# A change to a kernel

A Trainium2 kernel in raw Bass. Each change is traced through the code before it is run; then its result is given, and at the end why.

## The inputs

From the reference program:

~~~python
kernel_name = 'mk_decoder_preln_d2_seqx_r4_7f8960'
~~~

The reference program's inputs, by name, type and shape:

~~~text
x: float32 [16, 512, 256]
ctx_1024: float32 [16, 64, 256]
fside_BxSxS2_0: float32 [16, 512, 64]
mask_BxSxS2_bf1: bool [16, 512, 64]
mask_BxSxS2_ik1: int32 [16, 512, 64]
L0_attn_norm_w: float32 [256]
L0_attn_A_w: float32 [256, 256]
L0_attn_A_b: float32 [256]
L0_attn_B_w: float32 [256, 256]
L0_attn_C_w: float32 [256, 256]
L0_attn_D_w: float32 [256, 256]
L0_attn_out_w: float32 [256, 256]
L0_attn_out_b: float32 [256]
L0_xattn_Wq: float32 [256, 256]
L0_xattn_bq: float32 [256]
L0_xattn_Wk: float32 [256, 256]
L0_xattn_bk: float32 [256]
L0_xattn_Wv: float32 [256, 256]
L0_xattn_bv: float32 [256]
L0_xattn_Wo: float32 [256, 256]
L0_xattn_bo: float32 [256]
L0_ffn_W: float32 [256, 256]
L0_ffn_b: float32 [256]
L0_ffn_V_r: float32 [256, 32]
L0_ffn_C: float32 [256, 32]
L1_attn_W_ih: float32 [80, 256]
L1_attn_W_hh: float32 [80, 20]
L1_attn_b_ih: float32 [80]
L1_attn_b_hh: float32 [80]
L1_attn_W_mu: float32 [3, 20]
L1_attn_b_mu: float32 [3]
L1_attn_W_sig: float32 [1, 20]
L1_attn_b_sig: float32 [1]
L1_xattn_wq_k: float32 [256, 256]
L1_xattn_wq_b: float32 [256]
L1_xattn_wk_k: float32 [256, 256]
L1_xattn_wk_b: float32 [256]
L1_xattn_wv_k: float32 [256, 256]
L1_xattn_wv_b: float32 [256]
L1_xattn_wo_k: float32 [256, 256]
L1_xattn_wo_b: float32 [256]
L1_ffn_w_router: float32 [8, 256]
L1_ffn_w_fc: float32 [8, 128, 256]
L1_ffn_w_proj: float32 [8, 256, 128]
~~~

## The kernel

This version passes the check below. Parts that the changes do not touch are left out, as marked.

~~~python
from contextlib import ExitStack
import concourse.bass as bass
from concourse import mybir
ALU = mybir.AluOpType
ACT = mybir.ActivationFunctionType
F32 = mybir.dt.float32
BF16 = mybir.dt.bfloat16
AX_X = mybir.AxisListType.X
P = 128
B, S, D = 16, 512, 256
SK, H = 64, 16
GB = 4
NC_, NG = S // P, B // GB
NT = GB * P
NH = D // P
NP = H // 2
HD = D // H
PE_ = 20
NE = 8
STEPS = P // NG
EPS = 1e-5
FMAX = 3.4028234663852886e38
VW = 2 * HD + 2
LAYER0_UNITS = (12, 4)
def bodies(stage):
    return NG // 2 if stage < 2 else NG
def lane_unit(lane, stage, r):
    if stage < 2:
        return 0, stage, 2 * r + lane, 2 * stage + r, 2 * stage + r
    if lane == 0:
        return 0, stage, r, NG * (stage - 1) + r, NG * (stage - 1) + r
    return 1, stage - 2, r, NG * (stage - 2) + r, NG * (stage - 2) + LAYER0_UNITS[1] + r
def chunks_done(lane, c):
    return 2 * min(c + 1, 2) + (NG * max(c - 1, 0) if lane == 0 else 0)
LANES = [[lane_unit(lane, stage, r) for stage in range(NC_ + 2) if lane or stage < NC_ for r in range(bodies(stage))]
         for lane in range(2)]
class LayerNorm:
    def __init__(self, lane, sb, sem):
        name, self.first = f"ln{lane}", LAYER0_UNITS[lane]
        self.stats, self.mv = sb(f"{name}_stats", [P, GB, 6]), sb(f"{name}_mv", [P, GB, 2])
        self.ve, self.rstd = sb(f"{name}_ve", [P, 2, GB]), sb(f"{name}_rstd", [P, 2, GB])
        self.tmp = sb(f"{name}_tmp", [P, 4, GB])
        self.small, self.inv, self.normed = sem(f"{name}_small"), sem(f"{name}_inv"), sem(f"{name}_normed")
        self.turned, self.landed = sem(f"{name}_turned"), sem(f"{name}_landed")
    def before(self, layer, n, k):
        return 4 * n + k if layer == 0 else 4 * self.first + 2 * n + k - 4
    def before_small(self, layer, n, k):
        return 26 * n + (0, 11, 16, 21)[k] if layer == 0 else 26 * self.first + 10 * n + 5 * (k - 4)
    def before_roots(self, layer, n, k):
        return 5 * n + (0, 2, 3, 4)[k] if layer == 0 else 5 * self.first + 2 * n + k - 4
class Scan:
    def __init__(self, lane, sem):
        self.x_load, self.base_ready, self.p_ready = sem(f"x_load{lane}"), sem(f"base_ready{lane}"), sem(f"p_ready{lane}")
        self.t_act, self.u_ready, self.a_ready = sem(f"t_act{lane}"), sem(f"u_ready{lane}"), sem(f"a_ready{lane}")
        self.s_carry, self.c_ready, self.s_scan = sem(f"s_carry{lane}"), sem(f"c_ready{lane}"), sem(f"s_scan{lane}")
        self.g_ready, self.y_ready, self.x1_ready = sem(f"g_ready{lane}"), sem(f"y_ready{lane}"), sem(f"x1_ready{lane}")
        self.f_proj, self.f_base, self.x3_ready = sem(f"f_proj{lane}"), sem(f"f_base{lane}"), sem(f"x3_ready{lane}")
        self.xg_pe, self.xg_ready = sem(f"xg_pe{lane}"), sem(f"xg_ready{lane}")
        self.x3_store, self.xln_store = sem(f"x3_store{lane}"), sem(f"xln_store{lane}")
class Attention:
    def __init__(self, name, sem):
        self.q, self.q_ready, self.kbd = sem(f"{name}_q"), sem(f"{name}_q_ready"), sem(f"{name}_kbd")
        self.scores, self.masked, self.top = sem(f"{name}_scores"), sem(f"{name}_masked"), sem(f"{name}_top")
        self.shifted, self.exped, self.summed = sem(f"{name}_shifted"), sem(f"{name}_exped"), sem(f"{name}_summed")
        self.gated, self.turned, self.exT = sem(f"{name}_gated"), sem(f"{name}_turned"), sem(f"{name}_exT")
        self.pv, self.inv, self.o = sem(f"{name}_pv"), sem(f"{name}_inv"), sem(f"{name}_o")
        self.o_turned, self.oT, self.proj = sem(f"{name}_o_turned"), sem(f"{name}_oT"), sem(f"{name}_proj")
        self.base, self.done, self.v_load = sem(f"{name}_base"), sem(f"{name}_done"), sem(f"{name}_v_load")
        self.m_load, self.neg = sem(f"{name}_m_load"), sem(f"{name}_neg")
class Tiles:
    def __init__(self, name, sb):
        self.xres, self.xnat = sb(f"{name}_xres", [P, GB, D]), sb(f"{name}_xnat", [P, GB, D])
        self.xT, self.qT = sb(f"{name}_xT", [P, NH, NT]), sb(f"{name}_qT", [P, NH, NT])
        self.kg = sb(f"{name}_kg", [P, NH, GB, SK])
        self.kbd = [sb(f"{name}_kbd{i}", [P, NH, NE, SK]) for i in range(2)]
        self.vg = sb(f"{name}_vg", [P, GB, NP * VW])
        self.scratch = sb(f"{name}_scratch", [P, 3 * NH * GB * (P + 1)])
        self.ex = [self.scratch[:, i * H * SK:(i + 1) * H * SK].rearrange("p (a k) -> p a k", a=H) for i in range(2)]
        self.exT = self.scratch[:, 2 * H * SK:3 * H * SK].rearrange("p (j a t) -> p j a t", j=2, a=4)
        self.mx, self.sums, self.rs = sb(f"{name}_mx", [P, 4, NE]), sb(f"{name}_sums", [P, 4, NE]), sb(f"{name}_rs", [P, 4, NE])
        self.neg = sb(f"{name}_neg", [P, GB, SK])
def positive(value):
    return not (isinstance(value, int) and value <= 0)
def norm_steps(k, after, rms=False):
    steps = [("dve", "stat", 2 * k + h, 0.9, after[h:h + 1]) for h in range(2)]
    steps += [("pool", "root", k, 1.0, [("stat", 2 * k + 1)])]
    if rms:
        steps += [("dve", "rms", 0, 0.6, [("root", k)]), ("pool", "root", 9, 1.0, [("rms", 0)])]
    steps += [("dve", "norm", 2 * k + h, 0.65, [("root", 9 if rms else k)]) for h in range(2)]
    steps += [("pe", "turn", 2 * k + h, 0.45, [("norm", 2 * k + h)]) for h in range(2)]
    steps += [("act", "land", 2 * k + h, 0.5, [("turn", 2 * k + 1)]) for h in range(2)]
    return steps
def attention_steps(l, k):
    steps = [("pe", "query", h, 1.7, [("land", 2 * k + 1)]) for h in range(2)]
    steps += [("act", "qland", h, 0.6, [("query", h)]) for h in range(2)]
    steps += [("dve", "neg", 0, 0.2, [])]
    for u in range(2 * GB):
        steps += [
            ("pool", "keys", u, 1.0, [("score", u - 4)]),
            ("pe", "score", u, 0.85, [("qland", u % 2), ("keys", u), ("mask", u - 2)]),
            ("dve", "mask", u, 0.6, [("score", u), ("neg", 0), ("pturn", u - 4)]),
            ("dve", "max", u, 0.6, [("mask", u)]),
            ("pool", "shift", u, 1.0, [("max", u)]),
            ("act", "exp", u, 0.5, [("shift", u)])]
        if l == 1:
            steps += [("dve", "sums", u, 0.85, [("exp", u), ("o", u - 4)]), ("pool", "gate", u, 1.22, [("sums", u)])]
        steps += [
            ("pe", "pturn", u, 0.45, [("gate" if l else "exp", u), ("pland" if l else "o", u - 1)]),
            ("act", "pland", u, 0.5, [("pturn", u), ("pv", u - 2)]),
            ("pe", "pv", u, 0.8, [("pland", u), ("o", u - 1)]),
            ("dve", "o", u, 0.2 if l else 0.45, [("pv", u)] + ([("sums", u)] if l else []))]
    steps += [("pool", "orow", 0, 2.3, [("shift", 7)])]
    steps += [("pe", "oturn", h, 0.45, [("o", 4 * h + 3), ("mask", 7)]) for h in range(2)]
    steps += [("act", "oland", h, 0.5, [("oturn", 1)]) for h in range(2)]
    steps += [("pe", "proj", h, 1.75, [("oland", 1)]) for h in range(2)]
    steps += [("dve", "add", h, 0.65, [("proj", h), ("orow", 0)]) for h in range(2)]
    return steps
def layer0_steps():
    steps = norm_steps(0, [], rms=True)
    steps += [("dve", "base", 0, 1.4, [("rms", 0)]), ("pool", "brow", 0, 2.3, [("base", 0)]),
              ("sp", "loadx", 0, 0.1, [("base", 0), ("norm", 1)]), ("dve", "carryin", 0, 0.3, [])]
    before = [[], [], [], [("tanh", 0)], [("u", 0)], [("tanh", 1)], [("tanh", 2)], [("tanh", 3)]]
    for m in range(NH):
        for j in range(4):
            steps += [("pe", "product", 4 * m + j, 1.7, [("land", 1)] + before[4 * m + j])]
            if j != 1:
                steps += [("act", "tanh", 3 * m + max(j - 1, 0), 0.5, [("product", 4 * m + j)])]
        steps += [("dve", "u", m, 0.65, [("tanh", 3 * m), ("product", 4 * m + 1)]), ("dve", "a", m, 0.4, [("tanh", 3 * m + 1)])]
    steps += [("dve", "scan", 0, 1.15, [("a", 1), ("u", 1), ("carryin", 0)]), ("dve", "gated", 0, 1.3, [("scan", 0), ("tanh", 5)])]
    steps += [("pe", "out", h, 1.75, [("gated", 0)]) for h in range(2)]
    steps += [("dve", "x1", h, 0.65, [("out", h), ("brow", 0)]) for h in range(2)]
    steps += norm_steps(1, [("x1", 0), ("x1", 1)]) + attention_steps(0, 1)
    steps += [("sp", "loadc", 0, 0.1, [("pv", 7)])]
    steps += norm_steps(2, [("add", 0), ("add", 1)])
    steps += [("pool", "frow", 0, 2.3, [("norm", 5)])]
    steps += [("pe", "ffn", h, 1.75, [("land", 5)]) for h in range(2)]
    steps += [("dve", "x3", h, 0.65, [("ffn", h), ("frow", 0)]) for h in range(2)]
    steps += norm_steps(3, [("x3", 0), ("x3", 1)])
    steps += [("sp", "store", 0, 0.1, [("norm", 7)]),
              ("pe", "gatein", 0, 1.7, [("land", 7)]), ("act", "gatein", 1, 0.6, [("gatein", 0)])]
    return steps
def layer1_steps(c):
    steps = [("sp", "loadx3", 0, 0.1, []), ("pe", "rows", 0, 0.85, []), ("act", "rows", 1, 0.5, [("rows", 0)]),
             ("dve", "rows", 2, 3.3, [("rows", 0)]), ("dve", "rows", 3, 2.3, [("rows", 2), ("rows", 1)])]
    for i in range(c + 1):
        steps += [
            ("pe", "pos", i, 0.85, [("rows", 3), ("square", i - 1)]),
            ("act", "square", i, 0.5, [("pos", i), ("ctx", i - 2)]),
            ("act", "weight", i, 0.55, [("square", i)]),
            ("pool", "weight2", i, 1.25 if i < c else 2.6, [("weight", i)]),
            ("pe", "ctx", i, 2.6, [("weight2", i)])]
        if i >= 2:
            steps += [("sp", "history", i, 0.1, [("ctx", i - 2)])]
    steps += [("dve", "size", 0, 0.1, [("ctx", c)]), ("pool", "root", 8, 1.0, [("size", 0)])]
    steps += [("dve", "x4", h, 0.85, [("root", 8)]) for h in range(2)]
    steps += [("sp", "history", 9, 0.1, [("ctx", c)])]
    steps += norm_steps(4, [("x4", 0), ("x4", 1)]) + attention_steps(1, 4)
    steps += [("sp", "loadc", 0, 0.1, [("gate", 7), ("pv", 7)])]
    steps += norm_steps(5, [("add", 0), ("add", 1)])
    steps += [("pe", "router", 0, 2.4, [("land", 11)]), ("dve", "router", 1, 0.4, [("router", 0)]),
              ("act", "router", 2, 0.15, [("router", 1)]), ("dve", "router", 3, 0.5, [("router", 2)]),
              ("pe", "router", 4, 0.5, [("router", 3)]), ("act", "router", 5, 0.5, [("router", 4)])]
    for e in range(NE):
        steps += [
            ("pe", "hidden", e, 1.7, [("router", 5), ("kept", e - 2)]),
            ("act", "relu", e, 0.5, [("hidden", e), ("squared", e - 2)]),
            ("dve", "leaky", e, 0.65, [("relu", e)]),
            ("pe", "select", e, 0.25, [("leaky", e)]),
            ("dve", "kept", e, 0.65, [("select", e)]),
            ("act", "squared", e, 0.55, [("kept", e), ("expert", e - 2)]),
            ("pe", "expert", e, 1.75, [("squared", e)])]
    steps += [("dve", "x6", h, 0.65, [("expert", NE - 1)]) for h in range(2)]
    steps += [("sp", "store", 0, 0.1, [("x6", 1)])]
    return steps
def lstm_steps(count):
    steps = [("pool", "slots", k, 0.55, [("gates", 8 * k - 13)]) for k in range(count // 8)]
    for s in range(count):
        steps += [("pe", "gates", s, 0.15, [("state", s - 1), ("slots", s // 8)]), ("act", "tanh", s, 0.15, [("gates", s)]),
                  ("dve", "cell", s, 0.35, [("tanh", s)]), ("act", "tcell", s, 0.15, [("cell", s)]),
                  ("dve", "state", s, 0.35 if s % 8 < 7 else 0.75, [("tcell", s)])]
    return steps
HOPS = {"pe": 0.22, "act": 0.2, "dve": 0.18, "pool": 0.1, "sp": 0.2}
PACE = {0: (0.0, 4.0, 0.4), 1: (96.0, 16.0, 0.6), 2: (120.0, 0.0, 0.3), 3: (136.0, 0.0, 0.25), 4: (124.0, -22.0, 0.15),
        5: (0.0, 0.0, 0.15)}
HALVED = ("product", "query", "out", "proj", "ffn", "hidden", "expert", "gated", "base")
IDLE, FILL, WARM = 0.3, 0.9, (0, 4, 5)
def planned(stage):
    recurrence, (spread, lead, window) = P // bodies(stage), PACE[stage]
    streams = {0: layer0_steps() if stage < NC_ else [], 1: layer1_steps(stage - 2) if stage >= 2 else layer0_steps(),
               2: lstm_steps(recurrence) if 1 <= stage <= NC_ else []}
    steps, after, last = {}, {}, {}
    for stream, found in streams.items():
        for engine, family, index, takes, needs in found:
            needs = [(stream, x[0], 2 * x[1] + 1 if x[0] in HALVED else x[1]) for x in needs if x[1] >= 0]
            halves = 2 if family in HALVED else 1
            for index in range(halves * index, halves * index + halves):
                key = (stream, family, index)
                if (stream, engine, family) in last:
                    needs = needs + [last[stream, engine, family]]
                last[stream, engine, family] = key
                steps[key] = (engine, takes / halves, needs)
    for key, (_, _, needs) in steps.items():
        for x in needs:
            after.setdefault(x, []).append(key)
    rest = {}
    def remaining(key):
        if key not in rest:
            rest[key] = steps[key][1] + HOPS[steps[key][0]] + max([remaining(x) for x in after.get(key, [])], default=0.0)
        return rest[key]
    start, end, free, order = {}, {}, {}, []
    waiting = set(steps)
    while waiting:
        best = None
        for key in waiting:
            engine, takes, needs = steps[key]
            if any(x in waiting for x in needs):
                continue
            ready = max([end[x] + (HOPS[steps[x][0]] if steps[x][0] != engine else 0.1) for x in needs], default=0.0)
            rank = remaining(key) + lead * key[0]
            if key[0] == 2:
                ready = max(ready, spread * key[2] / recurrence) if key[1] == "gates" else ready
                rank += 1000.0
            begin = max(ready, free.get(engine, 0.0))
            offer = (round(begin / window), -rank, begin, key)
            if best is None or offer < best:
                best = offer
        key = best[3]
        engine, takes, _ = steps[key]
        start[key], end[key] = best[2], best[2] + takes
        free[engine] = end[key]
        waiting.remove(key)
        order.append((engine, *key))
    kept, last = [], 0.0
    for who, *key in order:
        key = tuple(key)
        if who == "pe":
            gap = start[key] - last
            if gap > IDLE and stage in WARM:
                kept += [("pe", 3, "warm", i) for i in range(int(gap * FILL / 0.22))]
            last = end[key]
        kept.append((who, *key))
    return kept
PLANS = {stage: planned(stage) for stage in range(6)}
def positions(c, g):
    return sum(range(1, c + 1)) * NG + (c + 1) * g
def run_stages(engine, name, step, lstm_step):
    def body(stage, r):
        for who, stream, family, index in PLANS[stage]:
            if who == name and stream == 2:
                c, per_body = stage - 1, P // bodies(stage)
                lstm_step(family, index, c, per_body * r, P * c + per_body * r, P * c // 8 + per_body // 8 * r)
            elif who == name and family == "warm":
                step(0, stage, family, index, 0, 0, 0, 0)
            elif who == name:
                layer, c, g, n, m = lane_unit(stream, stage, r)
                step(stream, layer, family, index, c, g, n, m)
    for stage in range(NC_ + 2):
        first = 1 if stage <= 2 else 0
        if first:
            body(stage, 0)
        with engine.Fori(first, bodies(stage)) as r:
            body(stage, r)
def decoder_program(nc, a, out):
    ctx = ExitStack()
    with ctx:
        def sb(name, shape, dt=F32):
            return ctx.enter_context(nc.sbuf_tensor(name, shape, dt))
        def ps(name, shape, dt=F32):
            return ctx.enter_context(nc.psum_tensor(name, shape, dt))
        def sem(name):
            return ctx.enter_context(nc.semaphore(name))
        x3_dram = nc.dram_tensor("x3_dram", [B, S, D], F32, kind="Internal").ap()
        xln_dram = nc.dram_tensor("xln_dram", [B, S, D], F32, kind="Internal").ap()
        k_dram = nc.dram_tensor("k_dram", [2, P, NH, B, SK], F32, kind="Internal").ap()
        v_dram = nc.dram_tensor("v_dram", [2, B, P, NP * VW], F32, kind="Internal").ap()
        ident = sb("ident", [P, P])
        tri = sb("tri", [P, P])
        headmask = sb("headmask", [P, NE])
        rank = sb("rank", [P, NE])
        neghalf = sb("neghalf", [P, GB])
        sel = sb("sel", [NE, NE, P], BF16)
        posl = sb("posl", [64, NC_, P])
        jrow = sb("jrow", [1, 2, S])
        wA = sb("wA", [P, NH, D])
# ... lines 285 to 307 left out
        R = sb("R", [P, B, 3 * P])
# ... lines 309 to 339 left out
        KT = [tiles[l].scratch[:, 0:NH * B * SK].rearrange("p (h b k) -> p h b k", h=NH, b=B) for l in range(2)]
        p0 = ps("p0", [P, 3 * NT])
        p1 = ps("p1", [P, 4 * NT])
# ... lines 343 to 357 left out
        l_in, l_pe, l_tanh, l_u, l_c, l_tc, l_h, l_t, l_out = (
            sem(n) for n in ("l_in", "l_pe", "l_tanh", "l_u", "l_c", "l_tc", "l_h", "l_t", "l_out"))
        x3_load, z_pe, z_small, z_exp, u_rows, pos_pe, pos_sq, pos_w, pos_m, pos_w2, ctx_pe, n_a, n_b, x4_ready = (
            sem(n) for n in ("x3_load", "z_pe", "z_small", "z_exp", "u_rows",
                             "pos_pe", "pos_sq", "pos_w", "pos_m", "pos_w2", "ctx_pe", "n_a", "n_b", "x4_ready"))
        r_pe, r_small, r_exp, r_oh, oh_pe, oh_ev, fc_pe, sel_pe, fc_relu, fc_sum, fc_mask, fc_sq, moe_pe, x6_ready, o_store = (
            sem(n) for n in ("r_pe", "r_small", "r_exp", "r_oh", "oh_pe", "oh_ev", "fc_pe", "sel_pe",
                             "fc_relu", "fc_sum", "fc_mask", "fc_sq", "moe_pe", "x6_ready", "o_store"))
        halves = lambda w: w.rearrange("(h p) n -> p h n", p=P)
        unit = lambda t, c, g: t[bass.ds(GB * g, GB), c * P:(c + 1) * P, :].rearrange("b t d -> t b d")
        NLOAD = 0
# ... lines 369 to 399 left out
        NLOAD = 16 * (len(loads) + len(late_loads))
        block = ctx.enter_context(nc.Block())
        @block.sync
        def _(sp):
# ... lines 404 to 420 left out
            def load_x(lane, c, g, n):
                l0 = scans[lane]
                if n:
                    sp.wait_ge(l0.base_ready, n)
                    sp.wait_ge(ln[lane].normed, 2 * ln[lane].before(0, n, 0) - 6)
                sp.dma_start(xin[lane], unit(a["x"], c, g)).then_inc(l0.x_load, 16)
            def load_context(lane, layer, c, g, m):
                t, w = at[lane], tiles[lane]
                if m:
                    sp.wait_ge(t.kbd, 2 * GB * m)
                    sp.wait_ge(t.pv, 2 * GB * m)
                    sp.wait_ge(t.neg, m)
                    if layer == 1 and m > LAYER0_UNITS[lane]:
                        sp.wait_ge(t.gated, 2 * GB * (m - LAYER0_UNITS[lane]))
                sp.dma_start(w.vg[:, :, :], v_dram[layer, bass.ds(GB * g, GB), :, :].rearrange("b p n -> p b n")
                             ).then_inc(t.v_load, 16)
                sp.dma_start(w.kg[:, :, :, :], k_dram[layer, :, :, bass.ds(GB * g, GB), :]).then_inc(t.m_load, 16)
                if layer == 0:
                    sp.dma_start(mask8[lane][:, :, :], unit(a["mask0"], c, g)).then_inc(t.m_load, 16)
                else:
                    sp.dma_start(mask32[:, :, :], unit(a["mask1"], c, g)).then_inc(t.m_load, 16)
                    sp.dma_start(gp[:, :, :], unit(a["fside"], c, g)).then_inc(t.m_load, 16)
            def load_history(i, c, g, n):
                used = positions(c, g) + (i - 1 if i >= 2 else 0)
                for lane in range(2):
                    sp.wait_ge(scans[lane].xln_store, 16 * chunks_done(lane, c))
                if n == 0:
                    sp.wait_ge(scans[1].base_ready, LAYER0_UNITS[1])
                    sp.wait_ge(ln[1].normed, 2 * ln[1].before(1, 0, 4))
                if positive(used):
                    sp.wait_ge(ctx_pe, used)
                sp.dma_start(xln[:, i % 2, :, :], unit(xln_dram, i, g)).then_inc(xln_load[i % 2], 16)
            def sp_step(lane, layer, family, index, c, g, n, m):
                l0 = scans[lane]
                later = LANES[lane][m + 1] if m + 1 < len(LANES[lane]) else None
                if family == "store" and layer == 0:
                    sp.wait_ge(ln[lane].normed, 2 * ln[lane].before(0, n, 4))
                    sp.dma_start(unit(xln_dram, c, g), tiles[lane].xnat[:, :, :]).then_inc(l0.xln_store, 16)
                    sp.dma_start(unit(x3_dram, c, g), tiles[lane].xres[:, :, :]).then_inc(l0.x3_store, 16)
                elif family == "store":
                    sp.wait_ge(x6_ready, 2 * n + 2)
                    sp.dma_start(unit(out, c, g), tiles[1].xres[:, :, :]).then_inc(o_store, 16)
                elif family == "loadx3":
                    if positive(n):
                        sp.wait_ge(o_store, 16 * n)
                    for k in range(2):
                        sp.wait_ge(scans[k].x3_store, 16 * (LAYER0_UNITS[k] if k else chunks_done(k, c)))
                    sp.dma_start(tiles[1].xres[:, :, :], unit(x3_dram, c, g)).then_inc(x3_load, 16)
                elif family == "history" and index < NC_:
                    load_history(index, c, g, n)
                elif later is None:
                    return
                elif family == "loadx" and later[0] == 0:
                    load_x(lane, *later[1:4])
                elif family == "loadc":
                    load_context(lane, later[0], later[1], later[2], m + 1)
                else:
                    for i in range(min(2, later[1] + 1)):
                        load_history(i, *later[1:4])
            for lane in range(2):
                load_x(lane, 0, lane, 0)
                load_context(lane, 0, 0, lane, 0)
            for stage in range(NC_ + 2):
                for r in range(bodies(stage)):
                    for who, lane, family, index in PLANS[stage]:
                        if who == "sp":
                            layer, c, g, n, m = lane_unit(lane, stage, r)
                            sp_step(lane, layer, family, index, c, g, n, m)
            sp.wait_ge(o_store, 16 * NC_ * NG)
        @block.tensor
        def _(pe):
            pe.wait_ge(w_load, NLOAD)
            for h in range(NH):
                i = pe.matmul(banks[0][0][:, h * D:(h + 1) * D], once[0:32, 3, h * P:(h + 1) * P], once[0:32, 2, :],
                              start=True, stop=True)
            i.then_inc(wf_pe, 1)
            n = 0
            for l in range(2):
                for m in range(NH):
                    for j in range(2):
# ... lines 501 to 520 left out
            def turn(l, h, src, done):
                for m in range(NH):
                    for b in (2 * h, 2 * h + 1):
                        i = pe.transpose(banks[l][m][:, b * P:(b + 1) * P], src[:, b, m * P:(m + 1) * P], ident[:, :])
                i.then_inc(done, 1)
            def project(l, b, x, w, done):
                for k in range(NH):
                    i = pe.matmul(pairs[l][:, b * D:(b + 1) * D], x[:, k, b * P:(b + 1) * P], w[:, k, :],
                                  start=(k == 0), stop=(k == NH - 1))
                if b % 2:
                    i.then_inc(done, 1)
            def attention_step(l, layer, family, i_, n, m):
# ... lines 533 to 552 left out
                u, (b, j), N = i_, divmod(i_, 2), 2 * GB * m + i_
                if family == "score":
                    if u < 2:
                        pe.wait_ge(t.q_ready, 2 * m + u + 1)
# ... lines 557 to 559 left out
                    pe.matmul(banks[l][j], w.qT[:, j, b * P:(b + 1) * P],
                              w.kbd[b % 2][:, j, :, :].rearrange("p a k -> p (a k)"), start=True, stop=True
                              ).then_inc(t.scores, 1)
                elif family == "pturn":
                    if layer == 0:
                        pe.wait_ge(t.exped, N + 1)
                    else:
                        pe.wait_ge(t.gated, 2 * GB * n + i_ + 1)
                    if u and l == 0:
                        pe.wait_ge(t.o, N)
                    elif u:
# ... lines 571 to 575 left out
                elif family == "pv":
# ... lines 577 to 581 left out
                    for p in range(4):
                        q = 4 * j + p
                        i = pe.matmul(o_bank[l][:, q * VW:(q + 1) * VW], w.exT[:, j, p, :], w.vg[:, b, q * VW:(q + 1) * VW],
                                      start=True, stop=True)
                    i.then_inc(t.pv, 1)
            def pe_lstm(family, s, c, time, k, pieces):
                if s % 8 == 0:
                    pe.wait_ge(l_in, pieces + s // 8 + 1)
                pe.wait_ge(l_t, k + s + 1)
                pe.matmul(pg[0:B, 0:80], slots[:, s % STEPS, :], wcat[:, :], start=True, stop=True).then_inc(l_pe, 1)
            def pe_step(lane, layer, family, i_, c, g, n, m):
                l0 = scans[lane]
                if family in ("query", "score", "pturn", "pv", "oturn", "proj"):
                    attention_step(lane, layer, family, i_, n, m)
                elif family == "warm":
                    pe.matmul(pg[:, :] if layer == 0 else banks[0][0], warm[:, 0:P], warm[:, :], start=True, stop=True)
                elif family == "turn":
                    k, h = divmod(i_, 2)
                    pe.wait_ge(ln[lane].normed, 2 * ln[lane].before(layer, n, k) + h + 1)
                    turn(lane, h, tiles[lane].xnat, ln[lane].turned)
                elif family == "product":
# ... lines 603 to 606 left out
                    elif i_ == 0:
                        pe.wait_ge(ln[lane].landed, 2 * ln[lane].before(0, n, 0) + 2)
                        if positive(n):
                            pe.wait_ge(l0.xg_ready, n)
                    elif i_ == 4:
# ... lines 612 to 618 left out
                    if k:
                        i.then_inc(l0.p_ready, 1)
                elif family == "out":
                    pe.wait_ge(l0.g_ready, n + 1)
                    project(lane, i_, tiles[lane].qT, wOut, l0.y_ready)
                elif family == "ffn":
                    pe.wait_ge(ln[lane].landed, 2 * ln[lane].before(0, n, 2) + 2)
                    project(lane, i_, tiles[lane].xT, wF, l0.f_proj)
                elif family == "gatein":
                    pe.wait_ge(ln[lane].landed, 2 * ln[lane].before(0, n, 3) + 2)
                    for k in range(NH):
                        i = pe.matmul(banks[lane][2][0:96, :], wih[:, k, :], tiles[lane].xT[:, k, :], start=(k == 0), stop=(k == NH - 1))
                    i.then_inc(l0.xg_pe, 1)
                elif family == "rows":
                    pe.wait_ge(l_out, 4 * NG * (c + 1))
                    pe.matmul(qc, wms[:, :], R[:, bass.ds(GB * g, GB), (c % 3) * P:(c % 3 + 1) * P],
                              start=True, stop=True).then_inc(z_pe, 1)
                elif family == "pos":
                    if i_ == 0:
                        pe.wait_ge(u_rows, 2 * n + 2)
                    else:
                        pe.wait_ge(pos_sq, positions(c, g) + i_)
                    pe.matmul(qb, posl[:, i_, :], urow[:, :], start=True, stop=True).then_inc(pos_pe, 1)
                elif family == "ctx":
                    pe.wait_ge(pos_w2, positions(c, g) + i_ + 1)
                    even, odd = c // 2 + 1, (c + 1) // 2
                    loaded = [sum(k // 2 + 1 for k in range(c)) * NG + even * g,
                              sum((k + 1) // 2 for k in range(c)) * NG + odd * g][i_ % 2] + i_ // 2 + 1
                    pe.wait_ge(xln_load[i_ % 2], 16 * loaded)
                    for b in range(GB):
                        pe.matmul(pairs[1][:, b * D:(b + 1) * D], wT[i_ % 2][:, b * P:(b + 1) * P], xln[:, i_ % 2, b, :],
                                  start=(i_ == 0 and b % 2 == 0), stop=(i_ == c), skip_group_check=True)
                    for b in range(GB):
                        i = pe.matmul(qc[:, b:b + 1], wsq[i_ % 2][:, b * P:(b + 1) * P], ones[:, :],
                                      start=(i_ == 0 and b == 0), stop=(i_ == c), skip_group_check=True)
                    i.then_inc(ctx_pe, 1)
                elif family == "router" and i_ == 0:
                    pe.wait_ge(ln[lane].landed, 2 * ln[lane].before(1, n, 5) + 2)
                    for b in range(GB):
                        for k in range(NH):
# ... lines 659 to 666 left out
                elif family == "hidden":
                    i_, k = divmod(i_, 2)
                    if k == 0 and i_ == 0:
                        pe.wait_ge(oh_ev, n + 1)
                    elif k == 0 and i_ >= 2:
                        pe.wait_ge(fc_mask, NE * n + i_ - 1)
                    i = pe.matmul(banks[1][2 + i_ % 2], wfc[:, k, i_ * P:(i_ + 1) * P], tiles[1].xT[:, k, :],
# ... lines 674 to 676 left out
                elif family == "select":
                    pe.wait_ge(fc_sum, NE * n + i_ + 1)
                    pe.matmul(banks[1][2 + i_ % 2], sel[:, i_, :], ohT[:, :], start=True, stop=True).then_inc(sel_pe, 1)
                elif family == "expert":
                    i_, half = divmod(i_, 2)
                    if half == 0:
                        pe.wait_ge(fc_sq, NE * n + i_ + 1)
                    for b in (2 * half, 2 * half + 1):
                        i = pe.matmul(pairs[1][:, b * D:(b + 1) * D], hq[i_ % 2][:, b * P:(b + 1) * P], wpj[:, i_, :],
                                      start=(i_ == 0 and b % 2 == 0), stop=(i_ == NE - 1), skip_group_check=True)
                    if half:
                        i.then_inc(moe_pe, 1)
            run_stages(pe, "pe", pe_step, pe_lstm)
        @block.scalar
        def _(act):
# ... lines 692 to 702 left out
            def act_lstm(family, s, c, time, k, pieces):
                if family == "tanh":
                    act.wait_ge(l_pe, k + s + 1)
                    act.activation(gates[:, 0:80], pg[0:B, 0:80], ACT.Tanh).then_inc(l_tanh, 1)
                else:
                    act.wait_ge(l_c, k + s + 1)
                    act.activation(tcell[:, :], gates[:, 80:100], ACT.Tanh, scale=0.5).then_inc(l_tc, 1)
            def act_step(lane, layer, family, i_, c, g, n, m):
# ... lines 711 to 746 left out
                elif family == "gatein":
                    act.wait_ge(l0.xg_pe, n + 1)
                    if c == 3:
                        act.wait_ge(z_pe, NG)
                    act.activation(R[0:96, bass.ds(GB * g, GB), (c % 3) * P:(c % 3 + 1) * P],
                                   banks[lane][2][0:96, :].rearrange("p (b t) -> p b t", b=GB), ACT.Identity,
                                   bias=biasG[:, 0:1]).then_inc(l0.xg_ready, 1)
                elif family == "rows":
                    act.wait_ge(z_pe, n + 1)
                    act.activation(zrow[:, 0, :], qc[96:97, :], ACT.Exp, scale=-1.0).then_inc(z_exp, 1)
                elif family == "square":
                    act.wait_ge(pos_pe, positions(c, g) + i_ + 1)
                    if i_ >= 2:
                        act.wait_ge(ctx_pe, positions(c, g) + i_ - 1)
                    act.activation(wT[i_ % 2][:, :], qb, ACT.Square).then_inc(pos_sq, 1)
                elif family == "weight":
                    act.wait_ge(pos_sq, positions(c, g) + i_ + 1)
                    act.activation(wT[i_ % 2][:, :], wT[i_ % 2][:, :], ACT.Exp, scale=-1.0).then_inc(pos_w, 1)
                elif family == "router" and i_ == 2:
                    act.wait_ge(r_small, 4 * n + 2)
                    act.activation(lg[:, 1, :, :], lg[:, 0, :, :], ACT.Exp).then_inc(r_exp, 1)
# ... lines 768 to 782 left out
        def _(dve):
# ... lines 784 to 841 left out
            def statistics(s, h, small, src):
                for b in (2 * h, 2 * h + 1):
                    i = dve.bn_stats(s.stats[:, b, :], src[:, b, :])
                i.then_inc(s.small, 1)
                dve.wait_ge(s.small, small + 2 * h + 1)
                dve.memset(s.tmp[:, 0, h:h + 1], 0.0)
                for b in (2 * h, 2 * h + 1):
                    i = dve.bn_aggr(s.mv[:, b, :], s.stats[:, b, :])
                i.then_inc(s.small, 1)
                if h:
                    dve.wait_ge(s.small, small + 4)
                    dve.tensor_scalar(s.ve[:, 0, :], s.mv[:, :, 1], EPS, None, ALU.add).then_inc(s.small, 1)
            def rms(s, small, roots):
                dve.wait_ge(s.inv, roots + 1)
                dve.tensor_tensor(s.tmp[:, 0, :], s.rstd[:, 0, :], s.rstd[:, 0, :], ALU.mult).then_inc(s.small, 1)
                dve.wait_ge(s.small, small + 6)
                dve.tensor_tensor(s.tmp[:, 1, :], s.tmp[:, 0, :], s.mv[:, :, 1], ALU.mult).then_inc(s.small, 1)
                dve.wait_ge(s.small, small + 7)
                dve.tensor_scalar(s.ve[:, 1, :], s.tmp[:, 1, :], EPS, None, ALU.add).then_inc(s.small, 1)
                dve.tensor_tensor(s.tmp[:, 2, :], s.mv[:, :, 0], s.rstd[:, 0, :], ALU.mult).then_inc(s.small, 1)
                dve.tensor_scalar(s.tmp[:, 0, :], s.rstd[:, 0, :], 1.0, None, ALU.add).then_inc(s.small, 1)
            def normalise(s, h, scale, src, dst):
                for b in (2 * h, 2 * h + 1):
                    i = dve.tensor_scalar(dst[:, b, :], src[:, b, :], s.mv[:, b, 0:1], scale[:, b:b + 1],
                                          ALU.subtract, ALU.mult)
                i.then_inc(s.normed, 1)
            def add_product(l, h, done):
                x = tiles[l].xres[:, 2 * h:2 * h + 2, :]
                dve.tensor_tensor(x, banks[l][h].rearrange("p (b d) -> p b d", b=2), x, ALU.add).then_inc(done, 1)
            def attention_step(l, layer, family, i_, n, m):
# ... lines 872 to 874 left out
                if family == "neg":
                    if layer == 0:
                        dve.wait_ge(t.m_load, 32 * n + 32)
                        dve.tensor_scalar(w.neg[:, :, :], mask8[l][:, :, :], 1.0, FMAX, ALU.subtract, ALU.mult).then_inc(t.neg, 1)
                    else:
                        dve.wait_ge(t.m_load, 32 * LAYER0_UNITS[l] + 48 * n + 48)
                        dve.tensor_scalar(w.neg[:, :, :], mask32[:, :, :], 1.0, 1e9, ALU.subtract, ALU.mult).then_inc(t.neg, 1)
                elif family == "mask":
                    if u == 0:
                        dve.wait_ge(t.neg, m + 1)
                    if u >= 4:
                        dve.wait_ge(t.turned, N - 3)
                    dve.wait_ge(t.scores, N + 1)
                    dve.tensor_tensor(w.ex[b % 2][:, heads, :], banks[l][j].rearrange("p (a k) -> p a k", a=NE),
                                      w.neg[:, b:b + 1, :].broadcast_to([P, NE, SK]), ALU.add).then_inc(t.masked, 1)
                elif family == "max":
                    dve.wait_ge(t.masked, N + 1)
# ... lines 892 to 914 left out
            def dve_step(lane, layer, family, i_, c, g, n, m):
                s, l0, w = ln[lane], scans[lane], tiles[lane]
                if family in ("neg", "mask", "max", "sums", "o", "add"):
                    attention_step(lane, layer, family, i_, n, m)
                elif family == "stat":
# ... lines 920 to 931 left out
                elif family == "norm":
# ... lines 933 to 938 left out
                    if h == 0:
                        dve.wait_ge(s.inv, s.before_roots(0, n, 0) + 2)
                        dve.tensor_tensor(s.tmp[:, 1, :], s.rstd[:, 0, :], s.rstd[:, 1, :], ALU.mult).then_inc(s.small, 1)
                        if positive(n):
                            dve.wait_ge(l0.xln_store, 16 * n)
                            dve.wait_ge(s.turned, 2 * s.before(0, n, 0))
                        dve.wait_ge(s.small, s.before_small(0, n, 0) + 11)
                    normalise(s, h, s.tmp[:, 1, :], xin[lane], w.xnat)
                elif family == "base":
                    if i_ == 0:
                        if positive(n):
                            dve.wait_ge(l0.x3_store, 16 * n)
                        dve.wait_ge(s.small, s.before_small(0, n, 0) + 10)
# ... lines 952 to 996 left out
                elif family == "x3":
# ... lines 998 to 1000 left out
                    add_product(lane, i_, l0.x3_ready)
                elif family == "rows":
                    position_rows(i_, c, g, n)
                elif family == "size":
                    dve.wait_ge(ctx_pe, positions(c, g) + c + 1)
                    dve.tensor_scalar(nrm[:, 0, :], qc[:, 0:GB], 1e-24, None, ALU.max).then_inc(n_a, 1)
                elif family == "x4":
                    if i_ == 0:
                        dve.wait_ge(n_b, n + 1)
# ... lines 1010 to 1041 left out
                elif family == "x6":
                    if i_ == 0:
                        dve.wait_ge(moe_pe, NE * n + NE)
                    add_product(1, i_, x6_ready)
            def position_rows(part, c, g, n):
                m3 = lambda j: mrow[:, j, :].rearrange("p (b t) -> p b t", b=GB)
                z3 = lambda j: zrow[:, j, :].rearrange("p (b t) -> p b t", b=GB)
                J = jrow[:, 0:1, c * P:(c + 1) * P].broadcast_to([1, GB, P])
                RJ = jrow[:, 1:2, c * P:(c + 1) * P].broadcast_to([1, GB, P])
# ... lines 1051 to 1058 left out
                    dve.tensor_tensor(z3(2), z3(2), J, ALU.mult).then_inc(z_small, 1)
                    dve.wait_ge(z_small, 5 * n + 2)
                    dve.tensor_tensor(m3(1)[:, :, 1:P + 1], z3(1), z3(2), ALU.add).then_inc(z_small, 1)
                    return
                dve.wait_ge(z_small, 5 * n + 3)
                dve.tensor_tensor_scan(mrow[:, 2, :], mrow[:, 0, :], mrow[:, 1, :], 0.0, ALU.mult, ALU.add).then_inc(z_small, 1)
                dve.wait_ge(z_exp, n + 1)
                dve.tensor_scalar(zrow[:, 0, :], zrow[:, 0, :], 1.0, 0.5 ** 0.5, ALU.add, ALU.mult).then_inc(z_small, 1)
                dve.wait_ge(z_small, 5 * n + 4)
                dve.tensor_scalar(mcarry[:, bass.ds(GB * g, GB)].rearrange("p (b o) -> p b o", o=1), m3(2)[:, :, P:P + 1],
                                  1.0, None, ALU.mult)
                dve.wait_ge(z_small, 5 * n + 5)
                dve.tensor_tensor(urow[0:1, :].rearrange("p (b t) -> p b t", b=GB), z3(0), RJ, ALU.mult).then_inc(u_rows, 1)
                dve.scalar_tensor_tensor(urow[32:33, :].rearrange("p (b t) -> p b t", b=GB), m3(2)[:, :, 1:P + 1], -1.0,
                                         z3(0), ALU.mult, ALU.mult).then_inc(u_rows, 1)
            def dve_lstm(family, s, c, time, k, pieces):
                k = k + s
                if family == "cell":
                    dve.wait_ge(l_tanh, k + 1)
                    dve.scalar_tensor_tensor(uprod[:, :], gates[:, 0:40], 1.0, gates[:, 60:100], ALU.add, ALU.mult).then_inc(l_u, 1)
                    dve.wait_ge(l_u, k + 1)
                    dve.scalar_tensor_tensor(gates[:, 80:100], uprod[:, 20:40], 0.5, uprod[:, 0:20], ALU.mult,
                                             ALU.add).then_inc(l_c, 1)
                    return
                dve.wait_ge(l_tc, k + 1)
                dve.scalar_tensor_tensor(hnew[0:B, 0:PE_], gates[:, 40:60], 1.0, tcell[:, :], ALU.add,
                                         ALU.mult).then_inc(l_h, 1)
                dve.wait_ge(l_h, k + 1)
                if s % STEPS == STEPS - 1:
                    dve.transpose(slots[96:128, 0:2, :].rearrange("p s b -> p (s b)"), hnew[:, :])
                dve.transpose(slots[96:128, s % STEPS + 1:s % STEPS + 3, :].rearrange("p s b -> p (s b)"), hnew[:, :]).then_inc(l_t, 1)
                if s % 8 == 7:
                    dve.wait_ge(l_t, k + 2)
                    dve.tensor_scalar(R[96:128, :, bass.ds((c % 3) * P + time + s - 7, 8)].rearrange("p b t -> p t b"),
                                      slots[96:128, s % STEPS - 6:s % STEPS + 2, :], 1.0, None, ALU.mult).then_inc(l_out, 1)
            run_stages(dve, "dve", dve_step, dve_lstm)
        @block.gpsimd
        def _(pool):
            pool.wait_ge(prep_done, 1)
            def add_row(l, row, done):
                w = tiles[l]
                pool.tensor_tensor(w.xres[:, :, :], w.xres[:, :, :],
                                   row[:, :].rearrange("p (o d) -> p o d", o=1).broadcast_to([P, GB, D]),
                                   ALU.add).then_inc(done, 1)
            def pool_lstm(family, i_, c, time, k, pieces):
                if i_ == 0:
                    for lane in range(2):
                        pool.wait_ge(scans[lane].xg_ready, chunks_done(lane, c))
                if positive(k - 24 + 8 * i_):
                    pool.wait_ge(l_pe, k - 24 + 8 * i_)
                at_ = 8 * (i_ % (STEPS // 8))
                pool.tensor_copy(slots[0:96, at_:at_ + 8, :],
                                 R[0:96, :, bass.ds((c % 3) * P + time + 8 * i_, 8)].rearrange("p b t -> p t b")
                                 ).then_inc(l_in, 1)
            def pool_step(lane, layer, family, i_, c, g, n, m):
                t, w, l0, s = at[lane], tiles[lane], scans[lane], ln[lane]
                b, j = divmod(i_, 2)
                N = 2 * GB * m + i_
                if family == "root":
                    if i_ == 8:
                        pool.wait_ge(n_a, n + 1)
                        pool.tensor_tensor(nrm[:, 1, :], nrm[:, 0, :], neghalf[:, :], ALU.pow).then_inc(n_b, 1)
                    elif i_ == 9:
# ... lines 1122 to 1134 left out
                elif family == "keys":
                    if i_ == 0:
                        pool.wait_ge(t.m_load, 32 * n + 32 if layer == 0 else 32 * LAYER0_UNITS[lane] + 48 * n + 48)
                    if positive(N - 3):
                        pool.wait_ge(t.scores, N - 3)
                    pool.tensor_tensor(
# ... lines 1141 to 1163 left out
def _constants():
    import numpy as np
    p = np.arange(P)
    gatesel = np.zeros((80, 80), np.float32)
    for j in range(PE_):
        gatesel[j, j] = gatesel[20 + j, 20 + j] = gatesel[60 + j, 40 + j] = 0.5
        gatesel[40 + j, 60 + j] = 1.0
    posl = np.zeros((64, NC_, P), np.float32)
    posl[0] = np.arange(S).reshape(NC_, P)
    posl[32] = 1.0
    j = np.arange(1, S + 1, dtype=np.float32)
    sel = np.repeat(np.eye(NE, dtype=np.float32)[:, :, None], P, axis=2)
    return {
        "c_ident": np.eye(P, dtype=np.float32), "c_tri": (p[:, None] <= p[None, :]).astype(np.float32),
        "c_headmask": (p[:, None] // HD == np.arange(NE)[None, :]).astype(np.float32),
        "c_rank": np.tile(np.arange(NE, 0, -1, dtype=np.float32), (P, 1)),
# ... lines 1180 to 1182 left out
def kernel(**inputs):
    import numpy as _np
    import concourse.bacc as _bacc
    from concourse import mybir as _mybir
    from concourse.bass_utils import run_bass_kernel_spmd as _run
    i = {k: _np.asarray(v) for k, v in inputs.items()}
    columns = lambda v: v.reshape(NH, P).T
# ... lines 1190 to 1212 left out
    data.update(_constants())
    nc = _bacc.Bacc("TRN2", target_bir_lowering=False, num_devices=1)
    arrays, args = {}, {}
    for name, v in data.items():
        v = _np.ascontiguousarray(v)
        arrays[f"in_{name}"] = v
        args[name] = nc.dram_tensor(f"in_{name}", v.shape, _mybir.dt.from_np(v.dtype), kind="ExternalInput").ap()
    out = nc.dram_tensor("out_0", (B, S, D), F32, kind="ExternalOutput").ap()
# ... lines 1221 to 1224 left out
~~~

## The check

Each version is built for the chip and then run in the instruction-level simulator with its race detector on. The run must end, and the outputs must be finite and agree with the reference within bounds. A version can fail by a data race, a semaphore race, a deadlock, NaN or inf, wrong values, a read of memory that it has not written, or a refusal by the build. The simulator fills memory that was never written with NaN and refuses most reads of bytes that still belong to an earlier tile.

## Change 1, to the kernel above

~~~diff
--- before.py
+++ after.py
@@ -90,7 +90,7 @@
     steps += [("pe", "turn", 2 * k + h, 0.45, [("norm", 2 * k + h)]) for h in range(2)]
     steps += [("act", "land", 2 * k + h, 0.5, [("turn", 2 * k + 1)]) for h in range(2)]
     return steps
-def attention_steps(l, k):
+def attention_steps(l, k, ahead=False):
     steps = [("pe", "query", h, 1.7, [("land", 2 * k + 1)]) for h in range(2)]
     steps += [("act", "qland", h, 0.6, [("query", h)]) for h in range(2)]
     steps += [("dve", "neg", 0, 0.2, [])]
@@ -98,7 +98,7 @@
         steps += [
             ("pool", "keys", u, 1.0, [("score", u - 4)]),
             ("pe", "score", u, 0.85, [("qland", u % 2), ("keys", u), ("mask", u - 2)]),
-            ("dve", "mask", u, 0.6, [("score", u), ("neg", 0), ("pturn", u - 4)]),
+            ("dve", "mask", u, 0.6, [("score", u), ("neg", 0), ("pturn", u - 4)] + ([("rows", 3)] if u == 0 and ahead else [])),
             ("dve", "max", u, 0.6, [("mask", u)]),
             ("pool", "shift", u, 1.0, [("max", u)]),
             ("act", "exp", u, 0.5, [("shift", u)])]
@@ -139,12 +139,11 @@
     steps += [("sp", "store", 0, 0.1, [("norm", 7)]),
               ("pe", "gatein", 0, 1.7, [("land", 7)]), ("act", "gatein", 1, 0.6, [("gatein", 0)])]
     return steps
-def layer1_steps(c):
-    steps = [("sp", "loadx3", 0, 0.1, []), ("pe", "rows", 0, 0.85, []), ("act", "rows", 1, 0.5, [("rows", 0)]),
-             ("dve", "rows", 2, 3.3, [("rows", 0)]), ("dve", "rows", 3, 2.3, [("rows", 2), ("rows", 1)])]
+def layer1_steps(c, ahead):
+    steps = [("sp", "loadx3", 0, 0.1, [])]
     for i in range(c + 1):
         steps += [
-            ("pe", "pos", i, 0.85, [("rows", 3), ("square", i - 1)]),
+            ("pe", "pos", i, 0.85, [("square", i - 1)]),
             ("act", "square", i, 0.5, [("pos", i), ("ctx", i - 2)]),
             ("act", "weight", i, 0.55, [("square", i)]),
             ("pool", "weight2", i, 1.25 if i < c else 2.6, [("weight", i)]),
@@ -154,7 +153,10 @@
     steps += [("dve", "size", 0, 0.1, [("ctx", c)]), ("pool", "root", 8, 1.0, [("size", 0)])]
     steps += [("dve", "x4", h, 0.85, [("root", 8)]) for h in range(2)]
     steps += [("sp", "history", 9, 0.1, [("ctx", c)])]
-    steps += norm_steps(4, [("x4", 0), ("x4", 1)]) + attention_steps(1, 4)
+    if ahead:
+        steps += [("pe", "rows", 0, 0.85, [("size", 0)]), ("act", "rows", 1, 0.5, [("rows", 0)]),
+                  ("dve", "rows", 2, 3.3, [("rows", 0)]), ("dve", "rows", 3, 2.3, [("rows", 2), ("rows", 1)])]
+    steps += norm_steps(4, [("x4", 0), ("x4", 1)]) + attention_steps(1, 4, ahead)
     steps += [("sp", "loadc", 0, 0.1, [("gate", 7), ("pv", 7)])]
     steps += norm_steps(5, [("add", 0), ("add", 1)])
     steps += [("pe", "router", 0, 2.4, [("land", 11)]), ("dve", "router", 1, 0.4, [("router", 0)]),
@@ -184,9 +186,9 @@
         5: (0.0, 0.0, 0.15)}
 HALVED = ("product", "query", "out", "proj", "ffn", "hidden", "expert", "gated", "base")
 IDLE, FILL, WARM = 0.3, 0.9, (0, 4, 5)
-def planned(stage):
+def planned(stage, ahead):
     recurrence, (spread, lead, window) = P // bodies(stage), PACE[stage]
-    streams = {0: layer0_steps() if stage < NC_ else [], 1: layer1_steps(stage - 2) if stage >= 2 else layer0_steps(),
+    streams = {0: layer0_steps() if stage < NC_ else [], 1: layer1_steps(stage - 2, ahead) if stage >= 2 else layer0_steps(),
                2: lstm_steps(recurrence) if 1 <= stage <= NC_ else []}
     steps, after, last = {}, {}, {}
     for stream, found in streams.items():
@@ -240,12 +242,13 @@
             last = end[key]
         kept.append((who, *key))
     return kept
-PLANS = {stage: planned(stage) for stage in range(6)}
+PLANS = {(stage, ahead): planned(stage, ahead) for stage in range(NC_ + 2) for ahead in (False, True)
+         if stage >= 2 or not ahead}
 def positions(c, g):
     return sum(range(1, c + 1)) * NG + (c + 1) * g
 def run_stages(engine, name, step, lstm_step):
-    def body(stage, r):
-        for who, stream, family, index in PLANS[stage]:
+    def body(stage, r, ahead=False):
+        for who, stream, family, index in PLANS[stage, ahead]:
             if who == name and stream == 2:
                 c, per_body = stage - 1, P // bodies(stage)
                 lstm_step(family, index, c, per_body * r, P * c + per_body * r, P * c // 8 + per_body // 8 * r)
@@ -253,13 +256,23 @@
                 step(0, stage, family, index, 0, 0, 0, 0)
             elif who == name:
                 layer, c, g, n, m = lane_unit(stream, stage, r)
+                if family == "rows":
+                    g, n, m = g + 1, n + 1, m + 1
                 step(stream, layer, family, index, c, g, n, m)
-    for stage in range(NC_ + 2):
-        first = 1 if stage <= 2 else 0
-        if first:
-            body(stage, 0)
-        with engine.Fori(first, bodies(stage)) as r:
+    for stage in range(2):
+        body(stage, 0)
+        with engine.Fori(1, bodies(stage)) as r:
             body(stage, r)
+    for stage in range(2, NC_ + 2):
+        for who, index in (("pe", 0), ("act", 1), ("dve", 2), ("dve", 3)):
+            if who == name:
+                layer, c, g, n, m = lane_unit(1, stage, 0)
+                step(1, layer, "rows", index, c, g, n, m)
+        if stage == 2:
+            body(stage, 0, ahead=True)
+        with engine.Fori(1 if stage == 2 else 0, NG - 1) as r:
+            body(stage, r, ahead=True)
+        body(stage, NG - 1)
 def decoder_program(nc, a, out):
     ctx = ExitStack()
     with ctx:
@@ -482,7 +495,7 @@
                 load_context(lane, 0, 0, lane, 0)
             for stage in range(NC_ + 2):
                 for r in range(bodies(stage)):
-                    for who, lane, family, index in PLANS[stage]:
+                    for who, lane, family, index in PLANS[stage, stage >= 2 and r < NG - 1]:
                         if who == "sp":
                             layer, c, g, n, m = lane_unit(lane, stage, r)
                             sp_step(lane, layer, family, index, c, g, n, m)
@@ -631,6 +644,8 @@
                     i.then_inc(l0.xg_pe, 1)
                 elif family == "rows":
                     pe.wait_ge(l_out, 4 * NG * (c + 1))
+                    if positive(n):
+                        pe.wait_ge(n_a, n)
                     pe.matmul(qc, wms[:, :], R[:, bass.ds(GB * g, GB), (c % 3) * P:(c % 3 + 1) * P],
                               start=True, stop=True).then_inc(z_pe, 1)
                 elif family == "pos":
@@ -1071,6 +1086,7 @@
                 dve.tensor_tensor(urow[0:1, :].rearrange("p (b t) -> p b t", b=GB), z3(0), RJ, ALU.mult).then_inc(u_rows, 1)
                 dve.scalar_tensor_tensor(urow[32:33, :].rearrange("p (b t) -> p b t", b=GB), m3(2)[:, :, 1:P + 1], -1.0,
                                          z3(0), ALU.mult, ALU.mult).then_inc(u_rows, 1)
+                dve.wait_ge(u_rows, 2 * n + 2)
             def dve_lstm(family, s, c, time, k, pieces):
                 k = k + s
                 if family == "cell":
~~~

### Trace

1. The diff, hunk by hunk.
- `attention_steps(l, k, ahead=False)`: in an ahead plan, DVE `mask` 0 also needs `("rows", 3)`.
- `layer1_steps(c, ahead)`: the four `rows` steps leave the start, and `pos` loses its plan edge to them. In ahead plans they return after `size`, before the norm and attention.
- `planned` and `PLANS` are keyed by (stage, ahead).
- `run_stages`: `rows` inside a body takes g+1, n+1, m+1. Stages 2 to 5 issue `rows` for g=0 first, run three ahead bodies, then one plain body.
- `sync`: plan choice by `r < NG - 1`.
- PE `rows`: new wait `n_a >= n` before writing PSUM `qc`.
- DVE `rows` part 3: trailing wait `u_rows >= 2*n + 2`.

2. Loop counts. Stage 2: standalone rows n=0, body 0 issues rows n=1, the Fori over r=1,2 issues rows n=2,3, and body 3 issues none. Stage 3: standalone n=4, r=0,1,2 issue n=5,6,7, and body 3 none. Stage 5 starts at 12, its loop gives 13,14,15, and g peaks at 3. Each of the 16 units has its rows exactly once and in order, so `z_pe`, `z_exp`, `z_small` (5 each) and `u_rows` (2 each) keep their counts. The tuple issued before a stage is filtered by `who == name`, so each engine gets its own part, and DVE gets 2 then 3.

3. Does a register value break `positive(n)`? In the loop n is an expression, so `positive` is True and the wait is issued. At n=0 it is an int and the wait is dropped. Body 0 of stage 2 gives int 1, so `n_a >= 1`.

4. Can PE overwrite `qc` while `size` still reads it? `size` of unit n-1 reads `qc[:, 0:GB]` and raises `n_a` to n on completion. PE rows n waits for n. For n=1 that is size 0; for n=6, size 5; for n=15, size 14. Closed by the new wait.

5. Can that wait hang? In the ahead plan PE `rows` needs `size`, `size` needs `ctx` c, and `ctx` precedes in PE order. DVE `rows` 2 comes after PE `rows` and after `size` in one global topological order. For n=4 standalone, `size` 3 belongs to a body already queued. `mask` 0 needs `rows` 3, which needs `rows` 2 and ACT `rows` 1; neither needs attention. The graph has no cycle. `pos` 0 of unit n waits `u_rows >= 2n+2`; those increments come from the preceding body or the standalone call. No hang.

6. Does the LSTM state exist when rows reads R? `l_out >= 4*NG*(c+1)`: for c=0, 16 increments. Stage 1 has two bodies of 64 steps, each giving 8, so 16. Stage 2 adds 4 bodies of 4, giving 32 for c=1. The standalone rows of stage 3 follows those on every queue, and PE's own LSTM matmuls are queued before it. No circular wait.

7. Reuse of R slots. ACT `gatein` with c=3 writes slot 0 and waits `z_pe >= NG`. The four reads of slot 0 are rows n=0..3, all issued in stage 2. Stage 3 reads slot 1 while its LSTM writes slot 2; stage 4 reads slot 2 and its LSTM writes slot 0. Disjoint.

8. `urow` is now written in unit n-1. Could `pos` of unit n-1 still be reading it? DVE part 3 of rows n follows z_pe from rows n, which followed `n_a >= n`, which followed `ctx_pe` of the last ctx. That ctx waits `pos_w2`, after the weight and square of the last `pos`. All reads are done. `zrow[:, 0]`, rewritten by ACT, follows the same chain: the prior `u_rows` writes were awaited by `pos` 0 of unit n-1. From stage 3 on, `mcarry` for g+1 was last written one stage earlier.

9. Is `qc` reused before ACT and DVE have read it? `turn` writes `banks[l][m]` with m in 0,1 and `score` writes `banks[l][j]`. The alias lines for `qc`, `qb`, `o_bank` and the lines for `query` and the `pturn` output are left out. For the users after the softmax: DVE part 3 waits `z_exp >= n+1`, so ACT's read is complete, and its `z_small` waits follow part 2. `mask` 0 is queued after the trailing wait, and exp, `pturn` and `pv` of unit 0 hang from `mask` 0 by semaphores. Any attention write to that bank from `pturn` or `pv` is therefore ordered. `x4` reads `pairs[1]`, where rows does not write under these names.

10. What if `mrow` or `zrow` lie in `tiles[1].scratch`? The lines are left out. `mask` 0 would then write `ex` on the same engine. The Trainium skill warns on its VectorE page that a same-engine read-after-write is not made safe by DRAIN; here too a wait or an explicit drain is needed. The last two instructions of rows each raise `u_rows`; `dve.wait_ge(u_rows, 2 * n + 2)` makes both complete before `mask`. The `mcarry` copy has no increment, but it is ahead of both in the strict FIFO, and it reads `mrow`. The engine finishes in order past it, so nothing prints a hazard here.

11. The longer life of `urow`: for n≥1 outside a stage's first unit it must survive attention and the experts. Every printed write to `urow` is in `position_rows`, and no printed write of attention, router or expert names it. Its declaration is among left-out lines, so an alias cannot be excluded; nothing printed indicates one.

12. PE `rows` against the previous expert use, for a standalone n=4: `hidden` and `select` 7 use `banks[1][3]`; `expert` 7 waits `fc_sq`, raised after `kept` 7, and is ahead of rows on PE. The readers are finished before rows writes.

13. SP issues no rows, and its plan choice matches the bodies, r=0..2 ahead and r=3 plain. Its waits are absolute counts, and `history` 9 needs only `ctx`. ACT `rows` waits `z_pe >= n+1` with the shifted n, so it reads its own result. No operand shape or engine changed.

14. Weighing: the riskiest new access is PE rows writing `qc` inside the previous unit, closed by `pe.wait_ge(n_a, n)`; the next is attention taking over that memory, closed by `rows` 3 before `mask` 0 plus the trailing `u_rows` wait. The residue is the hidden placement of `urow` and of the `query` output. The forecast is a pass.

Verdict before the run: it passes the check (chance of passing: 83 in 100).

### Result

The version failed with a data race.

~~~text
PsumBankConflict: PSUM bank conflict (core 0): PE WRITE(p1) and the earlier DVE READ(p1) both use PSUM bank 3, partitions 0-31, and nothing orders them: the earlier instruction is DVE instruction #5650 and engine PE is only synchronized with DVE instructions through #5649.
Prior Instruction I-21304 : DVE TensorTensor wait:S[moe_pe]>=R[DVE_tmp_21189] out=[dt.float32@l1_xres_set:[[1024, 128], [1, 512]]] in=[dt.float32@p1_set:[[2048, 128], [1, 512]], dt.float32@l1_xres_set:[[1024, 128], [1, 512]]] op=AluOpType.add  update:S[x6_ready]++1
Current Instruction I-7811 :  PE Matmult wait:S[xln_load0]>=R[PE_tmp_7808] out=[dt.float32@p1_set:[[2048, 128], [1, 256]]] in=[dt.float32@xln_set:[[2048, 128], [1, 256]], dt.float32@wT0_set:[[512, 128], [1, 128]]] start_tensor_calc=True stop_tensor_calc=False tile_size=(128, 128) tile_position=(0, 0) 
~~~

## Trying a fix

The current instruction, I-7811, is PE `ctx` 0: it waits on `xln_load0` and writes `pairs[1]` from `wT[0]`. The prior one, I-21304, is DVE `x6`: it waits on `moe_pe`, reads the same bank of `p1` and raises `x6_ready`. It is DVE #5650; PE is synchronized only through #5649. Before the change, DVE `rows` 2 and 3 of unit n stood behind `x6` of unit n-1 in DVE order, so the `u_rows >= 2*n + 2` wait of `pos` 0 also covered `x6`. Change 1 moved `rows` n into body n-1, after `size`, so that wait is met before `x6` runs. `expert` 7 needs only `kept` and `squared`. Missing is a PE wait for both `x6` halves of unit n-1, `x6_ready >= 2*n`. At `ctx` 0 it guards the first write to these banks and leaves `pos` free. Step 12 checked only banks[1][3]. Stage starts keep the old order through standalone `rows`.

~~~diff
--- before.py
+++ after.py
@@ -656,4 +656,6 @@
                     pe.matmul(qb, posl[:, i_, :], urow[:, :], start=True, stop=True).then_inc(pos_pe, 1)
                 elif family == "ctx":
+                    if i_ == 0 and positive(n):
+                        pe.wait_ge(x6_ready, 2 * n)
                     pe.wait_ge(pos_w2, positions(c, g) + i_ + 1)
                     even, odd = c // 2 + 1, (c + 1) // 2
~~~

Each unit raises `x6_ready` twice, so 2*n means that every `x6` through unit n-1 has finished reading, both banks included. The awaited `x6` needs no PE work queued behind `ctx` 0 of unit n, so no cycle arises, and the next increments follow that unit's own matmuls. The remaining risk is a second access that leaned on the old `rows` order, in hidden lines or aliases such as `urow`; the one found is closed, which favours a pass. Chance of passing: 86 in 100.

The patched version passed the check.

The pass confirms that `x6_ready >= 2 * n` at `ctx` 0 supplies the missing order; it says nothing of a chip, where the patched version was not run. The patch cures the fault: it waits for both `x6` halves, the last readers of `pairs[1]` in the previous unit. The lines that declare `pairs` and `banks` are left out; the message shows that one `x6` and `ctx` 0 meet in bank 3, and that the other half meets `ctx` 0 in the second bank is read from the names. `rows` stays ahead, and `pos` 0 is not held. What it gives up is an overlap of `ctx` 0 with the previous unit's `x6`, which is the fault itself wherever the two use the same bank.

## Why change 1 failed

The deciding rule is the simulator's: a PE write and a DVE read of one PSUM bank and quadrant need an order between them. The Trainium skill's PSUM page asks for the same by semaphore. Before the change, DVE queue order together with the `u_rows` wait protected these lines. A chip could collide or lose sums unread; the work between `pos` and `ctx` may usually hide it (not run).

The trace in hindsight. Step 12 stopped short. It treated a standalone `rows` at n=4, and named `hidden`, `select` and `expert` as the earlier users, but not `x6`, which reads after `expert`. Step 9 mentioned `x4` reading `pairs[1]` and asked only whether `rows` writes there. No step asked what `ctx` 0 overwrites, so step 14 weighed the wrong accesses, and its forecast of a pass was false.

Step 1 had recorded that `pos` lost its edge to `rows`, and step 5 that its `u_rows` increments now come from the preceding body or the standalone call. The assumption was that a count still correct still orders the same things. Listing what `u_rows >= 2*n + 2` used to imply would have shown `x6` of unit n-1. The gap is at r = 1, 2, 3 of stage 5; a stage's first unit has its `rows` issued after `x6`. The patched version closes it with a wait of its own.

Step 10 also inferred from FIFO order that the `mcarry` copy raises no hazard. The Trainium skill's VectorE page warns against resting a dependent read on the engine's order alone; here `dve.wait_ge(u_rows, 2 * n + 2)` stands behind the copy, and neither message nor run turned on it.

To carry over. When a producer is moved earlier across a loop body, list every access that its completion wait ordered by way of the engine's queue, and check that each reuse of a PSUM bank still waits for the last reader, here `x6` before `ctx` 0.
